# A change to a kernel

A Trainium2 kernel in Tile for eight cores. Each change is traced through the code before it is run; then its result is given, and at the end why.

## The inputs

From the reference program:

~~~python
kernel_name = 'mk_xattn_seq_d1_seqx_r4_59430a'
~~~

The reference program's inputs, by name, type and shape, before any split over the cores:

~~~text
x: bfloat16 [32, 128, 512]
ctx_2048: bfloat16 [32, 128, 512]
mask_1x1xSxS2_fc1: bfloat16 [1, 1, 128, 128]
mask_Bx1xSxS2_ff1: bfloat16 [32, 1, 128, 128]
L0_xattn_ln1_s: bfloat16 [512]
L0_xattn_ln1_b: bfloat16 [512]
L0_xattn_w_qkv: bfloat16 [512, 1536]
L0_xattn_b_qkv: bfloat16 [1536]
L0_xattn_w_ao: bfloat16 [512, 512]
L0_xattn_b_ao: bfloat16 [512]
L0_xattn_ln2_s: bfloat16 [512]
L0_xattn_ln2_b: bfloat16 [512]
L0_xattn_w_q: bfloat16 [512, 512]
L0_xattn_b_q: bfloat16 [512]
L0_xattn_w_kv: bfloat16 [512, 1024]
L0_xattn_b_kv: bfloat16 [1024]
L0_xattn_w_co: bfloat16 [512, 512]
L0_xattn_b_co: bfloat16 [512]
L0_xattn_ln3_s: bfloat16 [512]
L0_xattn_ln3_b: bfloat16 [512]
L0_xattn_w1: bfloat16 [512, 2048]
L0_xattn_b1: bfloat16 [2048]
L0_xattn_w2: bfloat16 [2048, 512]
L0_xattn_b2: bfloat16 [512]
~~~

## The kernel

This version passes the check below.

~~~python
import concourse.bass as bass
import concourse.tile as tile
from concourse import mybir
from concourse.masks import make_identity
from concourse.replica_groups import get_dma_mask_from_physical, logical_to_physical_core_id
F32 = mybir.dt.float32
BF = mybir.dt.bfloat16
A = mybir.AluOpType
AF = mybir.ActivationFunctionType
P = 128
H = 512
NH = 16
HD = 32
NB = 4
C4 = 4
EPS = 1e-5
SHIFT = 10000.0
INV = 1.0 / (HD ** 0.5)
SEQ = [('b', 0), ('b', 1), ('b', 2), ('b', 3), ('c', 0), ('c', 1), ('c', 2), ('d', (0,)), ('c', 3), ('d', (1,)), ('d', (2,)), ('d', (3,))]
PIECES = [[(0, H)], [(0, H)], [(0, H)], [(0, H // 2), (H // 2, H)]]
DMA_T = {('b', 2), ('d', 3), ('c', 3), ('b', 1), ('c', 2), ('b', 0), ('d', 1), ('b', 3), ('a', 3)}
MM_BANKS = 6
KEEP = 0.6
EVAC = 5.0
BIAS = {('dpre', (1, 2)): 5.9, ('mlp1', (1, 2)): -10.9, ('mlp1', (0, 1)): -17.6, ('cpre', 2): -129.4, ('dpre', (0, 1)): 2.8, ('mlp2', (2,)): 5.7,
        ('mlp2', (0, 1)): -4.1, ('load', 'sv'): -107.2, ('vec_table', 1): -41.5, ('enc_v', 1): -42.8, ('a', 3): -15.9, ('load', 'sq'): -55.6,
        ('enc_T', 0): -40.7, ('load', ('enc', 2)): -33.4, ('fold_bias', 'ao'): 3.1, ('enc_T', 2): 51.2, ('mlp2', (3,)): 6.3, ('dpre', (3,)): -0.4,
        ('load', 'ck'): -34.4, ('b_', 3): -6.0, ('a', 0): 37.9, ('load', 'sk'): -18.7, ('cpre', 0): 7.8, ('a', 1): 4.3,
        ('cpre', 1): -4.0, ('enc_v', 3): -9.3, ('mlp1', (1,)): 7.8, ('b_', 2): -2.2, ('enc_T', 1): 6.2, ('enc_k', 0): 18.1,
        ('c_', 1): 0.5, ('mlp1', (2,)): -9.0, ('c_', 3): -19.2, ('dpre', (2,)): 3.2, ('enc_k', 3): -5.2, ('c_', 2): -6.0,
        ('load', ('x', 1)): 8.8, ('enc_v', 2): -4.3, ('c_', 0): -5.2, ('fold_bias', 'co'): -13.3, ('enc_T', 3): -13.2, ('mlp1', (3,)): 20.0,
        ('enc_v', 0): -20.2, ('cpre', 3): 7.7, ('load', ('x', 2)): 3.8, ('enc_k', 1): 2.2, ('mlp2', (0,)): -13.7, ('load', ('enc', 0)): 2.3,
        ('load', ('enc', 1)): -4.3, ('a', 2): 2.1, ('b_', 0): 21.8, ('mlp1', (0,)): -26.8}
ENGINE = {('v', 0): 'DVE', ('enc_v', 1): 'ACT', ('sum', 'b_', 0): 'ACT', ('ke', 2): 'DVE', ('a', 2): 'ACT', ('q2e', 0): 'ACT',
        ('a', 0): 'ACT', ('b_', 2): 'DVE', ('ke', 1): 'DVE', ('b_', 0): 'ACT', ('d', 1): 'DVE', ('cpre', 0): 'ACT',
        ('v', 2): 'ACT', ('cpre', 3): 'ACT', ('xn', 'ln2_s', 2): 'ACT', ('v', 3): 'ACT', ('sum', 'b_', 3): 'ACT', ('sub', 'b_', 1): 1,
        ('xn', 'ln3_s', 0): 'ACT', ('sum', 'b_', 2): 'ACT', ('ke', 0): 'DVE', ('sub', 'c_', 2): 3, ('c_', 3): 'DVE', ('sub', 'b_', 3): 4,
        ('ke', 3): 'DVE', ('qe', 1): 'DVE', ('b_', 1): 'DVE', ('xn', 'ln3_s', 2): 'ACT', ('d', 3): 'ACT', ('enc_v', 0): 'DVE',
        ('sum', 'c_', 2): 'ACT', ('a', 1): 'DVE'}
_SH = ("core_a", "core_b", "hbm")
def input_shard_spec():
    return {
        "x": (_SH, None, None),
        "ctx_2048": (_SH, None, None),
        "mask_Bx1xSxS2_ff1": (_SH, None, None, None),
    }
ROWS = [[("L0_xattn_ln1_s", 4), ("L0_xattn_ln1_b", 4), ("L0_xattn_b_qkv", 12)],
        [("L0_xattn_ln2_s", 4), ("L0_xattn_ln2_b", 4), ("L0_xattn_ln3_s", 4), ("L0_xattn_ln3_b", 4), ("L0_xattn_b_q", 4),
         ("L0_xattn_b_kv", 8), ("L0_xattn_b1", 16)]]
class _Buf:
    def __init__(self, tag, bufs, make):
        self.tag, self.bufs, self.make = tag, bufs, make
        self.users, self.tile, self.given = [], None, False
class _Op:
    __slots__ = ("eng", "cost", "fn", "deps", "allocs", "prio", "start", "end", "left", "succ", "lat", "room")
class _Plan:
    def __init__(self):
        self.ops, self.last_w, self.readers = [], {}, {}
        self.tag = None
    def add(self, eng, cost, fn, rd=(), wr=(), after=(), lat=0.0):
        op = _Op()
        op.eng, op.cost, op.fn, op.prio, op.start, op.lat = eng, cost, fn, (BIAS.get(self.tag, 0.0), len(self.ops)), None, lat
        op.room = None
        deps, op.allocs = set(after), []
        for k in (*rd, *wr):
            b = k[0] if isinstance(k, tuple) and isinstance(k[0], _Buf) else k
            if isinstance(b, _Buf):
                if b not in op.allocs:
                    op.allocs.append(b)
                    b.users.append(op)
        for k in rd:
            deps.update(self.last_w.get(k, ()))
            self.readers.setdefault(k, []).append(op)
        for k in wr:
            deps.update(self.last_w.get(k, ()))
            deps.update(self.readers.pop(k, ()))
            self.last_w[k] = [op]
        deps.discard(op)
        op.deps = deps
        self.ops.append(op)
        return op
    def rank(self):
        waiting = {op: 0 for op in self.ops}
        for op in self.ops:
            for d in op.deps:
                waiting[d] += 1
        level = {op: 0.0 for op in self.ops}
        todo = [op for op in self.ops if not waiting[op]]
        while todo:
            op = todo.pop()
            level[op] += op.cost + (op.lat + 1.9 if op.lat else 0.0)
            op.prio = (-level[op] - op.prio[0] - (EVAC if op.eng != "PE" and any(b.tag == "mm" for b in op.allocs) else 0.0), op.prio[1])
            for d in op.deps:
                level[d] = max(level[d], level[op] + (0.2 if d.eng != op.eng else 0.0))
                waiting[d] -= 1
                if not waiting[d]:
                    todo.append(d)
    @staticmethod
    def room(banks, op):
        out = []
        for k, b in enumerate(banks):
            if b is None:
                out.append((0.0, k))
            elif all(u.start is not None for u in b.users):
                out.append((max(u.end + (0.0 if u.eng == op.eng else 0.2) for u in b.users), k))
        return sorted(out)
    def emit(self, filler):
        self.rank()
        free, given, order = {}, {}, []
        dma_free = 0.0
        banks = [None] * 8
        for op in self.ops:
            op.succ = []
        for op in self.ops:
            op.left = len(op.deps)
            for d in op.deps:
                d.succ.append(op)
        ready = [op for op in self.ops if not op.left]
        while ready:
            best = {}
            held = sum(b is not None and b.tag == "mm" and any(u.start is None for u in b.users) for b in banks)
            cap = 4 if any(len(op.allocs) > 3 and op.allocs[-1].tag == "S" for op in ready) else MM_BANKS
            for op in ready:
                t = free.get(op.eng, 0.0)
                blocked = False
                banks_wanted = 0
                for d in op.deps:
                    t = max(t, d.end if d.eng == op.eng else d.end + 0.2)
                for b in op.allocs:
                    if b.given:
                        continue
                    if not b.bufs:
                        banks_wanted += 1
                        if b.tag == "mm" and any(d.start is None for u in b.users for d in u.deps if d not in b.users):
                            blocked = True
                            break
                        continue
                    g = given.get(b.tag, [])
                    if len(g) >= b.bufs:
                        for u in g[-b.bufs].users:
                            if u.start is None:
                                blocked = True
                                break
                            t = max(t, u.end + (0.0 if u.eng == op.eng else 0.2))
                    if blocked:
                        break
                if blocked:
                    continue
                if banks_wanted:
                    room = self.room(banks, op)
                    if len(room) < banks_wanted or banks_wanted == 1 and held >= cap:
                        continue
                    t = max(t, room[banks_wanted - 1][0])
                best.setdefault(op.eng, []).append((t, op))
            assert best, "no operation can run"
            pick = None
            for eng, cand in best.items():
                t0 = max(min(t for t, _ in cand), free.get(eng, 0.0))
                t, op = min(((t, op) for t, op in cand if t <= t0 + 0.03), key=lambda c: c[1].prio)
                if pick is None or t < pick[0]:
                    pick = (t, op)
            t, op = pick
            new = [b for b in op.allocs if not b.given and not b.bufs]
            for b, (_, k) in zip(new, self.room(banks, op)):
                banks[k], b.bank = b, k
                op.room = _ if op.room is None else min(op.room, _)
            op.start = t
            free[op.eng] = t + op.cost
            op.end = t + op.cost
            if op.lat:
                dma_free = max(dma_free, t + 1.1) + op.lat
                op.end = dma_free + 0.95
            for b in op.allocs:
                if not b.given:
                    b.given = True
                    given.setdefault(b.tag, []).append(b)
            order.append(op)
            ready.remove(op)
            for n in op.succ:
                n.left -= 1
                if not n.left:
                    ready.append(n)
        assert len(order) == len(self.ops)
        order.sort(key=lambda o: o.start)
        idle = 0.0
        for op in order:
            if op.eng == "PE":
                if op.room is not None and op.start > 3.0:
                    n = int(KEEP * (op.start - max(idle, op.room)) / 0.27)
                    if n > 0:
                        filler([b for b in op.allocs if not b.bufs][0].bank, n)
                idle = op.end
            for b in op.allocs:
                b.tile = b.tile or (b.make() if b.bufs else b.make(b.bank))
            op.fn()
def kernel(tc, ins, outs):
    nc = tc.nc
    x_d, e_d = ins["x"], ins["ctx_2048"]
    W = {k[len("L0_xattn_"):]: v for k, v in ins.items() if k.startswith("L0_xattn_")}
    out_d = outs[0]
    import contextlib
    with contextlib.ExitStack() as es:
        const = es.enter_context(tc.tile_pool(name="const", bufs=1))
        work = es.enter_context(tc.tile_pool(name="work", bufs=2))
        psum = es.enter_context(tc.tile_pool(name="psum", bufs=1, space=bass.MemoryType.PSUM))
        plan = _Plan()
        add = plan.add
        COL = 0.53e-3
        def buf(tag, shape, dtype, bufs):
            return _Buf(tag, bufs, lambda: work.tile(shape, dtype, name=tag, bufs=bufs))
        def mm(shape=(P, H), dtype=F32):
            return _Buf("mm", 0, lambda k: psum.tile(list(shape), dtype, name=f"bank{k}"))
        ident = const.tile([P, P], BF, name="ident")
        mhalf = const.tile([P, 1], F32, name="mhalf")
        hund = const.tile([P, H], BF, name="hund")
        sv1 = [const.tile([P, NH, HD + 1], BF, name=f"sv{b}") for b in range(NB)]
        cv1 = [const.tile([P, NH, HD + 1], BF, name=f"cv{b}") for b in range(NB)]
        add("Pool", 0.6, lambda: make_identity(nc, ident[:]), wr=["ident"])
        add("Pool", 0.1, lambda: nc.gpsimd.memset(mhalf[:], -0.5), wr=["mhalf"])
        share = const.tile([P, H], BF, name="share")
        add("DVE", 0.6, lambda: nc.vector.memset(hund[:], 100.0), wr=["hund"])
        add("DVE", 0.6, lambda: nc.vector.memset(share[:], SHIFT / HD / 100.0), wr=["share"])
        primer = const.tile([P, 1], F32, name="primer")
        add("ACT", 1.5, lambda: nc.scalar.activation(out=primer[:], in_=hund[:, 0:1], func=AF.Exp, scale=-1.0), rd=["hund"], wr=["primer"])
        def ones():
            for t in (*sv1, *cv1):
                nc.vector.memset(t[:, :, HD:HD + 1], 1.0)
        add("DVE", 0.2, ones, wr=["ones"])
        def warm(bank=0, n=8):
            wps = psum.tile([P, H], F32, name=f"bank{bank}")
            for i in range(n):
                nc.tensor.matmul(wps[:], lhsT=hund[:, 0:P], rhs=hund[:], start=True, stop=True)
        add("PE", 3.4, warm, rd=["hund"])
        xt = const.tile([P, NB, H], BF, name="xt")
        enc = const.tile([P, NB, H], BF, name="enc")
        encT = const.tile([P, C4, NB, P], BF, name="encT")
        off = {}
        vrows = []
        for k, rows in enumerate(ROWS):
            n_rows = sum(n for _, n in rows)
            vrows.append((const.tile([n_rows, P], BF, name=f"vrow{k}"), const.tile([P, n_rows], F32, name=f"vcol{k}"), n_rows))
            r = 0
            for name, n in rows:
                off[name[len("L0_xattn_"):]] = (k, r)
                r += n
        def col(name, i, n=1):
            k, o = off[name]
            return vrows[k][1][:, o + i:o + i + n]
        def row_load(k, name, n, q):
            r = off[name[len("L0_xattn_"):]][1]
            q.dma_start(out=vrows[k][0][r:r + n, :], in_=ins[name].rearrange("(n p) -> n p", p=P))
        def load(mb, fn, key, eng="SP", cost=0.4, after=()):
            tag, plan.tag = plan.tag, ("load", key)
            add(eng, cost, fn, wr=[key], lat=mb * 3.15, after=after)
            plan.tag = tag
        late = []
        def x_load(b):
            load(0.125, lambda: nc.sync.dma_start(out=xt[:, b, :], in_=x_d[b]), ("x", b))
        x_load(0)
        for name, n in ROWS[0]:
            load(0.01, lambda name=name, n=n: row_load(0, name, n, nc.sync), name)
        w_t = {}
        def w_load(key, name, lo, c0, c1, kc, n):
            t = w_t.get(key)
            if t is None:
                t = w_t[key] = const.tile([P, kc, n], BF, name="w_" + key)
            src = W[name].rearrange("(c p) n -> p c n", p=P)
            return t, src
        def w_piece(key, name, lo=0, after=()):
            t, src = w_load(key, name, lo, 0, C4, C4, H)
            load(0.5, lambda: nc.sync.dma_start(out=t[:], in_=src[:, :, lo:lo + H]), key, after=after)
        def w1_piece(i, after=()):
            t, src = w_load("w1", "w1", 0, 0, C4, C4, 4 * H)
            load(0.5, lambda: nc.sync.dma_start(out=t[:, :, i * H:(i + 1) * H], in_=src[:, :, i * H:(i + 1) * H]), ("w1", i), after=after)
        def w2_piece(i, after=()):
            t, src = w_load("w2", "w2", 0, 0, C4, 16, H)
            load(0.5, lambda: nc.sync.dma_start(out=t[:, 4 * i:4 * i + 4, :], in_=src[:, 4 * i:4 * i + 4, :]), ("w2", i), after=after)
        for b in range(NB):
            load(0.125, lambda b=b: nc.sync.dma_start(out=enc[:, b, :], in_=e_d[b]), ("enc", b))
        w_piece("ck", "w_kv", 0)
        w_piece("sq", "w_qkv", 0)
        w_piece("sk", "w_qkv", H)
        x_load(1)
        w_piece("sv", "w_qkv", 2 * H)
        x_load(2)
        x_load(3)
        w_piece("cv", "w_kv", H)
        w_piece("ao", "w_ao")
        mself = const.tile([P, P], BF, name="mself")
        mcross = const.tile([P, NB, P], BF, name="mcross")
        bcast = {}
        def bcast_load(name):
            t = bcast[name] = const.tile([P, H], BF, name=name + "_bc")
            load(0.12, lambda: nc.gpsimd.dma_start(out=t[:], in_=W[name][:].unsqueeze(0).to_broadcast([P, H])), name + "_bc", "Pool", 0.6)
        bq = {n: const.tile([P, 4], F32, name=n + "_s") for n in ("b_qkv", "b_q")}
        def vec_table(k, bname):
            vrow, vcol, n_rows = vrows[k]
            t = mm((P, n_rows), BF)
            add("PE", 0.1, lambda: nc.tensor.transpose(t.tile[:], vrow[:], ident[0:n_rows, 0:n_rows]),
                rd=["ident"] + [name for name, _ in ROWS[k]], wr=[t])
            def fin():
                nc.vector.tensor_copy(vcol[:], t.tile[:])
                nc.vector.tensor_single_scalar(out=bq[bname][:], in_=col(bname, 0, 4), scalar=INV, op=A.mult)
            add("DVE", 0.3, fin, rd=[t], wr=[f"vcol{k}"])
        def layernorm_T(b, src, src_key, names, vk, dst, dst_key, dma, eng):
            mv, st, rs = buf("mv", [P, 2], F32, 4), buf("st", [P, 6], F32, 4), buf("rs", [P, 1], F32, 4)
            xn = buf("xn", [P, H], BF, 2)
            def stats():
                nc.vector.bn_stats(st.tile[:], src())
                nc.vector.bn_aggr(mv.tile[:], st.tile[:])
            add("DVE", 0.75, stats, rd=[src_key], wr=[st, mv])
            def rstd():
                nc.gpsimd.tensor_scalar(out=rs.tile[:], in0=mv.tile[:, 1:2], scalar1=EPS, scalar2=1.0, op0=A.add, op1=A.mult)
                nc.gpsimd.tensor_tensor(out=rs.tile[:], in0=rs.tile[:], in1=mhalf[:], op=A.pow)
            add("Pool", 0.75, rstd, rd=[mv, "mhalf"], wr=[rs])
            if ENGINE.get(("xn", names[0], b), "DVE") == "DVE":
                add("DVE", 0.33, lambda: nc.vector.tensor_scalar(out=xn.tile[:], in0=src(), scalar1=mv.tile[:, 0:1], scalar2=rs.tile[:],
                                                                 op0=A.subtract, op1=A.mult), rd=[src_key, mv, rs], wr=[xn])
            else:
                nb = buf("nb", [P, 1], F32, 4)
                add("Pool", 0.25, lambda: nc.gpsimd.tensor_scalar(out=nb.tile[:], in0=mv.tile[:, 0:1], scalar1=rs.tile[:], scalar2=-1.0,
                                                                 op0=A.mult, op1=A.mult), rd=[mv, rs], wr=[nb])
                add("ACT", 0.72, lambda: nc.scalar.activation(out=xn.tile[:], in_=src(), func=AF.Identity, bias=nb.tile[:], scale=rs.tile[:]),
                    rd=[src_key, rs, nb], wr=[xn])
            if dma:
                pt = buf("lnraw", [P, C4, P], BF, 2)
                add("SP", 1.15, lambda: nc.sync.dma_start_transpose(pt.tile[:], xn.tile[:]), rd=[xn], wr=[pt], lat=0.45)
            else:
                pt = mm((P, C4, P), BF)
                def tr():
                    for c in range(C4):
                        nc.tensor.transpose(pt.tile[:, c, :], xn.tile[:, c * P:(c + 1) * P], ident[:])
                add("PE", 4 * P * COL, tr, rd=[xn, "ident"], wr=[pt])
            def gb():
                for c in range(C4):
                    if eng == "DVE":
                        nc.vector.tensor_scalar(out=dst(c), in0=pt.tile[:, c, :], scalar1=col(names[0], c), scalar2=col(names[1], c),
                                                op0=A.mult, op1=A.add)
                    else:
                        nc.scalar.activation(out=dst(c), in_=pt.tile[:, c, :], func=AF.Identity, bias=col(names[1], c), scale=col(names[0], c))
            add(eng, 1.05 if eng == "DVE" else 1.4, gb, rd=[pt, vk], wr=[dst_key])
        def proj_T(out, w, w_key, lhs, lhs_keys, evac):
            ps = mm((P, C4, P))
            def mms():
                for j in range(4):
                    for c in range(C4):
                        nc.tensor.matmul(ps.tile[:, j, :], lhsT=w_t[w][:, c, j * P:(j + 1) * P], rhs=lhs(c), start=(c == 0), stop=(c == C4 - 1))
            add("PE", 16 * P * COL, mms, rd=[w, *lhs_keys], wr=[ps])
            if evac[0] == "q" and evac[3] == "DVE":
                def ev():
                    nc.vector.scalar_tensor_tensor(out=out.tile[:], in0=ps.tile[:], scalar=INV,
                                                   in1=bq[evac[1]][:].unsqueeze(2).to_broadcast([P, C4, P]), op0=A.mult, op1=A.add)
                add("DVE", 0.65, ev, rd=[ps, evac[2]], wr=[out])
            elif evac[3] == "DVE":
                add("DVE", 0.65, lambda: nc.vector.tensor_tensor(out=out.tile[:], in0=ps.tile[:], in1=col(evac[1], 4, 4).unsqueeze(2).to_broadcast([P, C4, P]),
                                                                 op=A.add), rd=[ps, evac[2]], wr=[out])
            else:
                def ev():
                    for j in range(4):
                        bias, scale = (bq[evac[1]][:, j:j + 1], INV) if evac[0] == "q" else (col(evac[1], 4 + j), 1.0)
                        nc.scalar.activation(out=out.tile[:, j, :], in_=ps.tile[:, j, :], func=AF.Identity, bias=bias, scale=scale)
                add("ACT", 1.0, ev, rd=[ps, evac[2]], wr=[out])
        def proj_V(dst, dst_key, w, lhs, lhs_keys, eng):
            ps = mm()
            def mms():
                for c in range(C4):
                    nc.tensor.matmul(ps.tile[:], lhsT=lhs(c), rhs=w_t[w][:, c, :], start=(c == 0), stop=(c == C4 - 1))
            add("PE", 4 * H * COL, mms, rd=[w, *lhs_keys], wr=[ps])
            def ev():
                src = ps.tile[:].rearrange("p (h d) -> p h d", d=HD)
                if eng == "ACT":
                    nc.scalar.copy(dst[:, :, 0:HD], src)
                else:
                    nc.vector.tensor_copy(dst[:, :, 0:HD], src)
            add(eng, 0.55, ev, rd=[ps, "ones"], wr=[dst_key])
        def fold_bias(name, dst, dst_key, bname, lo, w, b, vk):
            bvb = buf("bvb", [P, C4, P], BF, 1)
            add("DVE", 0.35, lambda: nc.vector.tensor_copy(bvb.tile[:], col(bname, lo, C4).unsqueeze(2).to_broadcast([P, C4, P])),
                rd=[vk], wr=[bvb])
            ps = mm()
            def mms():
                for c in range(C4):
                    nc.tensor.matmul(ps.tile[:], lhsT=bvb.tile[:, c, :], rhs=w_t[w][:, c, :], start=(c == 0), stop=(c == C4 - 1))
            add("PE", 4 * H * COL, mms, rd=[bvb, w], wr=[ps])
            add("DVE", 0.6, lambda: nc.vector.tensor_tensor(out=dst[:], in0=ps.tile[:], in1=bcast[b][:], op=A.add), rd=[ps, b + "_bc"], wr=[dst_key])
        table = {"exp": [], "gelu": [], "scores": []}
        def attention(qT, q_key, kT, k_keys, v1, v_key, mask, mask_key, w, dst, resid, dma):
            exp_after = table["gelu"]
            pool = {1: (0,), 2: (0, 2), 3: (0, 1, 2), 4: (0, 1, 2, 3)}[ENGINE.get(("sub", *plan.tag), 2)]
            S = [_Buf("S", 0, lambda k: psum.tile([P, 4, P], F32, name=f"bank{k}")) for g in range(4)]
            def scores():
                for g in range(4):
                    nc.tensor.matmul(S[g].tile[:].rearrange("p c k -> p (c k)"), lhsT=hund[32 * g:32 * g + 32, 0:P], rhs=share[32 * g:32 * g + 32, :],
                                     start=True, stop=False, tile_position=(32 * g, 0), skip_group_check=True)
                for c in range(4):
                    for g in range(4):
                        nc.tensor.matmul(S[g].tile[:, c, :], lhsT=qT(g, c), rhs=kT(g, c), start=False, stop=(c == 3),
                                         tile_position=(32 * g, 0), skip_group_check=True)
            table["scores"] = [add("PE", 0.8, scores, rd=["hund", "share", q_key, *k_keys], wr=S, after=table["scores"])]
            nm, mx = buf("nm", [P, 16], F32, 2), buf("mx", [P, 16], F32, 2)
            Pt, PT = buf("Pt", [P, 4, 4, P], BF, 2), buf("PT", [P, 4, 4, P], BF, 2)
            for g in range(4):
                T = buf("T", [P, 4, P], F32, 4)
                def masked(g=g, T=T):
                    for c in range(4):
                        hh = 4 * g + c
                        nc.vector.tensor_tensor_reduce(out=T.tile[:, c, :], in0=S[g].tile[:, c, :], in1=mask, op0=A.mult, op1=A.max,
                                                       scale=1.0, scalar=-3e38, accum_out=mx.tile[:, hh:hh + 1])
                    if g not in pool:
                        nc.vector.tensor_single_scalar(out=nm.tile[:, 4 * g:4 * g + 4], in_=mx.tile[:, 4 * g:4 * g + 4], scalar=-1.0, op=A.mult)
                add("DVE", 0.85 + 0.08 * (g not in pool), masked, rd=[S[g], mask_key], wr=[T, (mx, g), (nm, g)])
                if g in pool:
                    add("Pool", 1.0, lambda g=g, T=T: nc.gpsimd.tensor_tensor(
                        out=T.tile[:], in0=T.tile[:], in1=mx.tile[:, 4 * g:4 * g + 4].unsqueeze(2).to_broadcast([P, 4, P]), op=A.subtract),
                        rd=[(mx, g)], wr=[T])
                    e = add("ACT", 0.53 + (1.3 if exp_after and not table["exp"] else 0.0), lambda g=g, T=T: nc.scalar.activation(out=Pt.tile[:, g], in_=T.tile[:], func=AF.Exp, scale=1.0),
                            rd=[T], wr=[(Pt, g)], after=exp_after)
                else:
                    def ex(g=g, T=T):
                        for c in range(4):
                            hh = 4 * g + c
                            nc.scalar.activation(out=Pt.tile[:, g, c, :], in_=T.tile[:, c, :], func=AF.Exp, bias=nm.tile[:, hh:hh + 1], scale=1.0)
                    e = add("ACT", 1.18 + (1.3 if exp_after and not table["exp"] else 0.0), ex, rd=[T, (nm, g)], wr=[(Pt, g)], after=exp_after)
                table["exp"].append(e)
                if g % 2 == 1:
                    tr = add("SP", 1.15, lambda g=g: nc.sync.dma_start_transpose(PT.tile[:, g - 1:g + 1].rearrange("p g c q -> p (g c) q"),
                                                                           Pt.tile[:, g - 1:g + 1].rearrange("p g c q -> p (g c q)")),
                        rd=[(Pt, g - 1), (Pt, g)], wr=[(PT, g // 2)], lat=0.9)
                    if late:
                        late.pop(0)([tr])
            ctx = buf("ctx", [P, H], BF, 2)
            for gp in range(2):
                o, rec = mm((P, 8, HD + 1)), buf("rec", [P, 8], F32, 4)
                def pv(gp=gp, o=o):
                    for i in range(8):
                        g, c = 2 * gp + i // 4, i % 4
                        nc.tensor.matmul(o.tile[:, i, :], lhsT=PT.tile[:, g, c, :], rhs=v1[:, 4 * c + g, :], start=True, stop=True)
                add("PE", 0.4, pv, rd=[(PT, gp), v_key], wr=[o])
                def norm(gp=gp, o=o, rec=rec):
                    ctx_v = ctx.tile[:].rearrange("p (c g d) -> p g c d", c=4, g=4)
                    nc.vector.reciprocal(rec.tile[:], o.tile[:, :, HD])
                    nc.vector.tensor_tensor(out=ctx_v[:, 2 * gp:2 * gp + 2], in0=o.tile[:, :, 0:HD].rearrange("p (g c) d -> p g c d", g=2),
                                            in1=rec.tile[:].rearrange("p (g c) -> p g c", g=2).unsqueeze(3).to_broadcast([P, 2, 4, HD]), op=A.mult)
                add("DVE", 0.66, norm, rd=[o], wr=[(ctx, gp), rec])
            ctxT = buf("ctxT", [P, C4, P], BF, 2)
            if dma:
                add("SP", 1.15, lambda: nc.sync.dma_start_transpose(ctxT.tile[:], ctx.tile[:]), rd=[(ctx, 0), (ctx, 1)], wr=[ctxT], lat=0.45)
            else:
                pt = mm((P, C4, P), BF)
                def tr():
                    for c in range(C4):
                        nc.tensor.transpose(pt.tile[:, c, :], ctx.tile[:, c * P:(c + 1) * P], ident[:])
                add("PE", 4 * P * COL, tr, rd=[(ctx, 0), (ctx, 1), "ident"], wr=[pt])
                if on("ACT") == "ACT":
                    add("ACT", 0.5, lambda: nc.scalar.copy(ctxT.tile[:], pt.tile[:]), rd=[pt], wr=[ctxT])
                else:
                    add("DVE", 0.4, lambda: nc.vector.tensor_copy(ctxT.tile[:], pt.tile[:]), rd=[pt], wr=[ctxT])
            ps = mm()
            def mms():
                for c in range(C4):
                    nc.tensor.matmul(ps.tile[:], lhsT=ctxT.tile[:, c, :], rhs=w_t[w][:, c, :], start=(c == 0), stop=(c == C4 - 1))
            add("PE", 4 * H * COL, mms, rd=[ctxT, w], wr=[ps])
            if ENGINE.get(("sum", *plan.tag), "DVE") == "DVE":
                add("DVE", 0.62, lambda: nc.vector.tensor_tensor(out=dst.tile[:], in0=ps.tile[:], in1=resid.tile[:], op=A.add), rd=[ps, resid], wr=[dst])
            else:
                add("ACT", 0.6, lambda: nc.scalar.copy(dst.tile[:], ps.tile[:]), rd=[ps], wr=[dst])
                add("Pool", 1.1, lambda: nc.gpsimd.tensor_tensor(out=dst.tile[:], in0=dst.tile[:], in1=resid.tile[:], op=A.add), rd=[resid], wr=[dst])
        ckT = const.tile([P, C4, NB, P], BF, name="ckT")
        mine = const.tile([P, NB, H], BF, name="mine")
        every = const.tile([P, 7, NB * H], BF, name="every")
        bias_ao = const.tile([P, H], F32, name="bias_ao")
        bias_co = const.tile([P, H], F32, name="bias_co")
        qT, kT, xb, x1, q2, x2, lnT3, xb3 = ({} for _ in range(8))
        def enc_T(b):
            pt = mm((P, C4, P), BF)
            def tr():
                for c in range(C4):
                    nc.tensor.transpose(pt.tile[:, c, :], enc[:, b, c * P:(c + 1) * P], ident[:])
            add("PE", 0.45, tr, rd=[("enc", b), "ident"], wr=[pt])
            if b % 2:
                add("ACT", 0.5, lambda: nc.scalar.copy(encT[:, :, b, :], pt.tile[:]), rd=[pt], wr=[("encT", b)])
            else:
                add("DVE", 0.4, lambda: nc.vector.tensor_copy(encT[:, :, b, :], pt.tile[:]), rd=[pt], wr=[("encT", b)])
        def enc_k(j):
            ps = mm()
            def mms():
                for c in range(C4):
                    nc.tensor.matmul(ps.tile[:], lhsT=w_t["ck"][:, c, j * P:(j + 1) * P], rhs=encT[:, c].rearrange("p b t -> p (b t)"),
                                     start=(c == 0), stop=(c == C4 - 1))
            add("PE", 4 * H * COL, mms, rd=["ck"] + [("encT", b) for b in range(NB)], wr=[ps])
            add("ACT", 0.58, lambda: nc.scalar.activation(out=ckT[:, j].rearrange("p b t -> p (b t)"), in_=ps.tile[:], func=AF.Identity,
                                                          bias=col("b_kv", j), scale=1.0), rd=[ps, "vcol1"], wr=[("ckT", j)])
        def enc_v(b):
            proj_V(cv1[b], ("cv1", b), "cv", lambda c: encT[:, c, b, :], [("encT", b)], on("DVE"))
        def a(b):
            lnT = buf("lnT", [P, C4, P], BF, 3)
            layernorm_T(b, lambda: xt[:, b, :], ("x", b), ("ln1_s", "ln1_b"), "vcol0", lambda c: lnT.tile[:, c, :], lnT, ("a", b) in DMA_T, on("DVE" if b == 0 else "ACT"))
            keys = [lnT]
            qT[b], kT[b] = buf("qT", [P, C4, P], BF, 3), buf("kT", [P, C4, P], BF, 3)
            proj_T(qT[b], "sq", None, lambda c: lnT.tile[:, c, :], keys, ("q", "b_qkv", "vcol0", ENGINE.get(("qe", b), "DVE")))
            proj_T(kT[b], "sk", None, lambda c: lnT.tile[:, c, :], keys, ("k", "b_qkv", "vcol0", ENGINE.get(("ke", b), "ACT")))
            proj_V(sv1[b], ("sv1", b), "sv", lambda c: lnT.tile[:, c, :], keys, ENGINE.get(("v", b), "ACT"))
        def b_(b):
            xb[b] = buf("xb", [P, H], F32, 4)
            x1[b] = buf("x1", [P, H], F32, 5)
            add("Pool", 1.1, lambda: nc.gpsimd.tensor_tensor(out=xb[b].tile[:], in0=xt[:, b, :], in1=bias_ao[:], op=A.add),
                rd=[("x", b), "bias_ao"], wr=[xb[b]])
            sl = lambda t, g, c: t.tile[32 * g:32 * g + 32, c, :]
            attention(lambda g, c: sl(qT[b], g, c), qT[b], lambda g, c: sl(kT[b], g, c), [kT[b]], sv1[b], ("sv1", b),
                             mself[:], "mself", "ao", x1[b], xb[b], ("b", b) in DMA_T)
        def cpre(b):
            lnT = buf("lnT", [P, C4, P], BF, 3)
            layernorm_T(b, lambda: x1[b].tile[:], x1[b], ("ln2_s", "ln2_b"), "vcol1", lambda c: lnT.tile[:, c, :], lnT, ("q", b) in DMA_T, on("ACT"))
            q2[b] = buf("qT", [P, C4, P], BF, 3)
            proj_T(q2[b], "q", None, lambda c: lnT.tile[:, c, :], [lnT], ("q", "b_q", "vcol1", ENGINE.get(("q2e", b), "DVE")))
        def c_(b):
            r = buf("xb", [P, H], F32, 4)
            x2[b] = buf("x1", [P, H], F32, 5)
            add("Pool", 1.1, lambda: nc.gpsimd.tensor_tensor(out=r.tile[:], in0=x1[b].tile[:], in1=bias_co[:], op=A.add),
                rd=[x1[b], "bias_co"], wr=[r])
            k_keys = [("ckT", j) for j in range(4)]
            attention(lambda g, c: q2[b].tile[32 * g:32 * g + 32, c, :], q2[b], lambda g, c: ckT[32 * g:32 * g + 32, c, b, :], k_keys,
                          cv1[b], ("cv1", b), mcross[:, b, :], "mcross", "co", x2[b], r, ("c", b) in DMA_T)
        def dpre(g):
            n = len(g)
            lnT3[g] = buf(f"lnT3_{n}", [P, C4, n, P], BF, 2 if n == 1 else 1)
            for i, b in enumerate(g):
                layernorm_T(b, lambda b=b: x2[b].tile[:], x2[b], ("ln3_s", "ln3_b"), "vcol1", lambda c, i=i: lnT3[g].tile[:, c, i, :], (lnT3[g], i), ("d", b) in DMA_T, ENGINE.get(("d", b), "ACT"))
                xb3[b] = buf("xb", [P, H], F32, 4)
                if (g, b) == (SEQ[-1][1], g[-1]):
                    add("Pool", 1.2, lambda: nc.gpsimd.memset(every[0:1, 0, 0:1], 0.0), wr=["every"], after=[o for o in plan.ops if o.eng == "Pool"])
                add("Pool", 1.1, lambda b=b: nc.gpsimd.tensor_tensor(out=xb3[b].tile[:], in0=x2[b].tile[:], in1=bcast["b2"][:], op=A.add),
                    rd=[x2[b], "b2_bc", "every"], wr=[xb3[b]])
        hT = {}
        def mlp1(g):
            n = len(g)
            per = 4 // n
            hT[g] = buf(f"hT_{n}", [P, 16, n * P], BF, 2 if all(len(x[1]) == 1 for x in SEQ if x[0] == "d") else 1)
            gelus = []
            for jj in range(16 // per):
                ps = mm((P, per, n * P))
                def mms(ps=ps, jj=jj):
                    for k in range(per):
                        j = per * jj + k
                        for c in range(C4):
                            nc.tensor.matmul(ps.tile[:, k, :], lhsT=w_t["w1"][:, c, j * P:(j + 1) * P],
                                             rhs=lnT3[g].tile[:, c].rearrange("p b t -> p (b t)"), start=(c == 0), stop=(c == C4 - 1))
                add("PE", 4 * H * COL, mms, rd=[("w1", per * jj // 4)] + [(lnT3[g], i) for i in range(n)], wr=[ps])
                def gl(ps=ps, jj=jj):
                    for k in range(per):
                        j = per * jj + k
                        nc.scalar.activation(out=hT[g].tile[:, j, :], in_=ps.tile[:, k, :], func=AF.Gelu_apprx_tanh, bias=col("b1", j), scale=1.0)
                gelus.append(add("ACT", per * (0.15 + 0.1 * n) + (1.3 if jj == 0 else 0), gl, rd=[ps, "vcol1"],
                                 wr=[(hT[g], per * jj + k) for k in range(per)], after=table["exp"]))
            table["gelu"] = table["gelu"] + gelus if not table["exp"] else gelus
            table["exp"] = []
        def mlp2(g):
            last = ()
            for i, b in enumerate(g):
                for lo, hi in PIECES[b]:
                    n = hi - lo
                    ps = mm((P, n))
                    for q in range(4):
                        def mms(q=q, ps=ps, i=i, lo=lo, hi=hi):
                            for c in range(4 * q, 4 * q + 4):
                                nc.tensor.matmul(ps.tile[:], lhsT=hT[g].tile[:, c, i * P:(i + 1) * P], rhs=w_t["w2"][:, c, lo:hi], start=(c == 0), stop=(c == 15))
                        op = add("PE", 4 * n * COL, mms, rd=[("w2", q)] + [(hT[g], 4 * q + k) for k in range(4)], wr=[ps], after=last)
                    last = [op]
                    add("DVE", 0.1 + n * 1.04e-3, lambda b=b, ps=ps, lo=lo, hi=hi: nc.vector.tensor_tensor(
                        out=mine[:, b, lo:hi], in0=ps.tile[:], in1=xb3[b].tile[:, lo:hi], op=A.add), rd=[ps, xb3[b]], wr=[("mine", b, lo)])
        def stage(f, *args):
            plan.tag = (f.__name__, args[0])
            return f(*args)
        def on(default):
            return ENGINE.get(plan.tag, default)
        stage(vec_table, 0, "b_qkv")
        stage(a, 0)
        load(0.05, lambda: nc.gpsimd.dma_start(out=mself[:], in_=ins["mask_1x1xSxS2_fc1"][0, 0]), "mself", "Pool", 0.6)
        for name, n in ROWS[1]:
            load(0.01, lambda name=name, n=n: row_load(1, name, n, nc.gpsimd), name, "Pool", 0.55)
        bcast_load("b_ao")
        for b in range(NB):
            stage(enc_T, b)
        stage(vec_table, 1, "b_q")
        w_load("q", "w_q", 0, 0, C4, C4, H)
        w_load("co", "w_co", 0, 0, C4, C4, H)
        w_load("w1", "w1", 0, 0, C4, C4, 4 * H)
        w_load("w2", "w2", 0, 0, C4, 16, H)
        late.append(lambda t: w_piece("q", "w_q", 0, t))
        late.append(lambda t: w_piece("co", "w_co", 0, t))
        for i in range(4):
            late.append(lambda t, i=i: w1_piece(i, t))
        for i in range(4):
            late.append(lambda t, i=i: w2_piece(i, t))
        load(0.12, lambda: nc.gpsimd.dma_start(out=mcross[:], in_=ins["mask_Bx1xSxS2_ff1"].rearrange("b o q k -> q (b o) k")), "mcross", "Pool", 0.8)
        bcast_load("b_co")
        bcast_load("b2")
        stage(fold_bias, "ao", bias_ao, "bias_ao", "b_qkv", 8, "ao", "b_ao", "vcol0")
        crossed = False
        for name, arg in SEQ:
            if name == "b":
                if arg:
                    stage(a, arg)
                stage(b_, arg)
            elif name == "c":
                if not crossed:
                    crossed = True
                    for j in range(4):
                        stage(enc_k, j)
                    stage(fold_bias, "co", bias_co, "bias_co", "b_kv", 4, "co", "b_co", "vcol1")
                stage(enc_v, arg)
                stage(cpre, arg)
                stage(c_, arg)
            else:
                stage(dpre, arg)
                stage(mlp1, arg)
                stage(mlp2, arg)
        with tc.manual_schedule():
            plan.emit(warm)
        pieces = [(b, lo, hi) for b in range(NB) for lo, hi in PIECES[b]]
        with tc.collective(replica_groups=[list(range(8))], shared_outs=[every[:]], sems=len(pieces)) as cc:
            for arm in tc.SwitchCoreId([mybir.EngineType.Pool, mybir.EngineType.SP], n=128):
                me = arm.logical % 8
                root_phys = logical_to_physical_core_id(arm.logical - me)
                masks = {}
                for r in range(1, 8):
                    masks[r] = get_dma_mask_from_physical(logical_to_physical_core_id(arm.logical - me + r), root_phys)
                if me == 0:
                    cc.wait_entry_barrier(synchronizes=[every[:]])
                    for k, (b, lo, hi) in enumerate(pieces):
                        cc.wait_inc(cc.sems[k], sum(bin(m).count("1") for m in masks.values()), acquire=[every[:, :, b * H + lo:b * H + hi]])
                    for b, lo, hi in pieces:
                        if b == 0 or b == NB - 1:
                            for bb in range(NB - 1) if b == 0 else (b,):
                                nc.sync.dma_start(out=out_d[bb, :, lo:hi], in_=mine[:, bb, lo:hi])
                        nc.sync.dma_start(out=out_d[4 + b:32:4, :, lo:hi].rearrange("r p f -> p r f"), in_=every[:, :, b * H + lo:b * H + hi])
                else:
                    for k, (b, lo, hi) in enumerate(pieces):
                        cc.remote_dma(every[:, me - 1, b * H + lo:b * H + hi], mine[:, b, lo:hi], remote_sem=cc.sems[k],
                                      pid=root_phys % 8, routing_id=arm.pa.rid, dma_engine_mask=masks[me])
~~~

## The check

Each version is built for the chip and then run in the instruction-level simulator with its race detector on. The run must end, and the outputs must be finite and agree with the reference within bounds. A version can fail by a data race, a semaphore race, a deadlock, NaN or inf, wrong values, a read of memory that it has not written, or a refusal by the build. The simulator fills memory that was never written with NaN and refuses most reads of bytes that still belong to an earlier tile. Tile gives a tile its slot at its first write; tiles of one tag take their slots in the order in which the code first writes them, while other ready work may be reordered; a deadlock over slots is found when the kernel is built.

## Change 1, to the kernel above

~~~diff
--- before.py
+++ after.py
@@ -18,25 +18,24 @@
 INV = 1.0 / (HD ** 0.5)
 SEQ = [('b', 0), ('b', 1), ('b', 2), ('b', 3), ('c', 0), ('c', 1), ('c', 2), ('d', (0,)), ('c', 3), ('d', (1,)), ('d', (2,)), ('d', (3,))]
 PIECES = [[(0, H)], [(0, H)], [(0, H)], [(0, H // 2), (H // 2, H)]]
-DMA_T = {('b', 2), ('d', 3), ('c', 3), ('b', 1), ('c', 2), ('b', 0), ('d', 1), ('b', 3), ('a', 3)}
+DMA_T = {('b', 0), ('c', 2), ('q', 1), ('c', 0), ('a', 3), ('c', 1), ('b', 1)}
 MM_BANKS = 6
 KEEP = 0.6
 EVAC = 5.0
-BIAS = {('dpre', (1, 2)): 5.9, ('mlp1', (1, 2)): -10.9, ('mlp1', (0, 1)): -17.6, ('cpre', 2): -129.4, ('dpre', (0, 1)): 2.8, ('mlp2', (2,)): 5.7,
-        ('mlp2', (0, 1)): -4.1, ('load', 'sv'): -107.2, ('vec_table', 1): -41.5, ('enc_v', 1): -42.8, ('a', 3): -15.9, ('load', 'sq'): -55.6,
-        ('enc_T', 0): -40.7, ('load', ('enc', 2)): -33.4, ('fold_bias', 'ao'): 3.1, ('enc_T', 2): 51.2, ('mlp2', (3,)): 6.3, ('dpre', (3,)): -0.4,
-        ('load', 'ck'): -34.4, ('b_', 3): -6.0, ('a', 0): 37.9, ('load', 'sk'): -18.7, ('cpre', 0): 7.8, ('a', 1): 4.3,
-        ('cpre', 1): -4.0, ('enc_v', 3): -9.3, ('mlp1', (1,)): 7.8, ('b_', 2): -2.2, ('enc_T', 1): 6.2, ('enc_k', 0): 18.1,
-        ('c_', 1): 0.5, ('mlp1', (2,)): -9.0, ('c_', 3): -19.2, ('dpre', (2,)): 3.2, ('enc_k', 3): -5.2, ('c_', 2): -6.0,
-        ('load', ('x', 1)): 8.8, ('enc_v', 2): -4.3, ('c_', 0): -5.2, ('fold_bias', 'co'): -13.3, ('enc_T', 3): -13.2, ('mlp1', (3,)): 20.0,
-        ('enc_v', 0): -20.2, ('cpre', 3): 7.7, ('load', ('x', 2)): 3.8, ('enc_k', 1): 2.2, ('mlp2', (0,)): -13.7, ('load', ('enc', 0)): 2.3,
-        ('load', ('enc', 1)): -4.3, ('a', 2): 2.1, ('b_', 0): 21.8, ('mlp1', (0,)): -26.8}
-ENGINE = {('v', 0): 'DVE', ('enc_v', 1): 'ACT', ('sum', 'b_', 0): 'ACT', ('ke', 2): 'DVE', ('a', 2): 'ACT', ('q2e', 0): 'ACT',
-        ('a', 0): 'ACT', ('b_', 2): 'DVE', ('ke', 1): 'DVE', ('b_', 0): 'ACT', ('d', 1): 'DVE', ('cpre', 0): 'ACT',
-        ('v', 2): 'ACT', ('cpre', 3): 'ACT', ('xn', 'ln2_s', 2): 'ACT', ('v', 3): 'ACT', ('sum', 'b_', 3): 'ACT', ('sub', 'b_', 1): 1,
-        ('xn', 'ln3_s', 0): 'ACT', ('sum', 'b_', 2): 'ACT', ('ke', 0): 'DVE', ('sub', 'c_', 2): 3, ('c_', 3): 'DVE', ('sub', 'b_', 3): 4,
-        ('ke', 3): 'DVE', ('qe', 1): 'DVE', ('b_', 1): 'DVE', ('xn', 'ln3_s', 2): 'ACT', ('d', 3): 'ACT', ('enc_v', 0): 'DVE',
-        ('sum', 'c_', 2): 'ACT', ('a', 1): 'DVE'}
+BIAS = {('mlp2', (2, 3)): 28.0, ('b_', 0): 35.3, ('mlp2', (1, 2)): -23.0, ('mlp1', (1, 2)): 12.6, ('dpre', (1, 2)): -16.0, ('mlp1', (2, 3)): -25.1,
+        ('enc_v', 0): -49.8, ('dpre', (2, 3)): -6.0, ('dpre', (0, 1)): 13.1, ('mlp1', (0, 1)): 6.8, ('enc_T', 2): -13.0, ('load', ('enc', 3)): -50.6,
+        ('mlp1', (1,)): -52.2, ('load', ('x', 3)): -4.5, ('cpre', 0): 13.6, ('fold_bias', 'co'): -11.1, ('c_', 2): -4.3, ('c_', 3): -9.7,
+        ('enc_T', 1): -8.9, ('load', 'sv'): -12.0, ('enc_T', 0): -25.1, ('cpre', 3): -0.5, ('load', ('x', 1)): -1.4, ('load', ('enc', 1)): -11.3,
+        ('c_', 1): 9.8, ('dpre', (1,)): 34.9, ('load', 'sq'): -16.0, ('mlp1', (0,)): 14.9, ('mlp2', (0,)): -0.5, ('load', ('enc', 0)): 20.1,
+        ('load', 'ao'): 36.1, ('cpre', 1): 17.4, ('b_', 1): -6.5, ('mlp1', (3,)): 2.9, ('fold_bias', 'ao'): -10.9, ('dpre', (0,)): 19.0,
+        ('a', 0): -7.8, ('enc_k', 3): 24.6, ('cpre', 2): 1.5, ('mlp2', (2,)): -0.5, ('load', ('enc', 2)): -10.7, ('enc_v', 1): 1.0,
+        ('load', 'sk'): -17.5, ('enc_T', 3): 1.3, ('load', 'ck'): -2.2, ('enc_v', 2): 12.0, ('b_', 2): 4.1, ('mlp1', (2,)): 13.8,
+        ('enc_k', 2): 10.0, ('enc_v', 3): 3.6, ('enc_k', 0): -5.5}
+ENGINE = {('enc_v', 3): 'DVE', ('c_', 1): 'DVE', ('c_', 3): 'DVE', ('v', 1): 'ACT', ('c_', 0): 'DVE', ('cpre', 3): 'DVE',
+        ('b_', 3): 'ACT', ('cpre', 1): 'ACT', ('sub', 'b_', 3): 4, ('qe', 0): 'ACT', ('v', 3): 'DVE', ('ke', 1): 'ACT',
+        ('a', 3): 'DVE', ('sub', 'b_', 1): 4, ('q2e', 2): 'DVE', ('sub', 'c_', 2): 4, ('sum', 'c_', 3): 'ACT', ('sum', 'b_', 2): 'ACT',
+        ('xn', 'ln3_s', 3): 'ACT', ('a', 1): 'ACT', ('d', 3): 'ACT', ('a', 0): 'DVE', ('sum', 'c_', 2): 'ACT', ('xn', 'ln3_s', 0): 'ACT',
+        ('q2e', 3): 'ACT', ('d', 1): 'ACT', ('qe', 3): 'DVE', ('c_', 2): 'DVE', ('sub', 'b_', 0): 4, ('b_', 0): 'DVE'}
 _SH = ("core_a", "core_b", "hbm")
 def input_shard_spec():
     return {
@@ -289,9 +288,9 @@
         mself = const.tile([P, P], BF, name="mself")
         mcross = const.tile([P, NB, P], BF, name="mcross")
         bcast = {}
-        def bcast_load(name):
+        def bcast_load(name, lo=0):
             t = bcast[name] = const.tile([P, H], BF, name=name + "_bc")
-            load(0.12, lambda: nc.gpsimd.dma_start(out=t[:], in_=W[name][:].unsqueeze(0).to_broadcast([P, H])), name + "_bc", "Pool", 0.6)
+            load(0.12, lambda: nc.gpsimd.dma_start(out=t[:], in_=W[name][lo:lo + H].unsqueeze(0).to_broadcast([P, H])), name + "_bc", "Pool", 0.6)
         bq = {n: const.tile([P, 4], F32, name=n + "_s") for n in ("b_qkv", "b_q")}
         def vec_table(k, bname):
             vrow, vcol, n_rows = vrows[k]
@@ -360,29 +359,20 @@
                         bias, scale = (bq[evac[1]][:, j:j + 1], INV) if evac[0] == "q" else (col(evac[1], 4 + j), 1.0)
                         nc.scalar.activation(out=out.tile[:, j, :], in_=ps.tile[:, j, :], func=AF.Identity, bias=bias, scale=scale)
                 add("ACT", 1.0, ev, rd=[ps, evac[2]], wr=[out])
-        def proj_V(dst, dst_key, w, lhs, lhs_keys, eng):
+        def proj_V(dst, dst_key, w, lhs, lhs_keys, eng, bias):
             ps = mm()
             def mms():
                 for c in range(C4):
                     nc.tensor.matmul(ps.tile[:], lhsT=lhs(c), rhs=w_t[w][:, c, :], start=(c == 0), stop=(c == C4 - 1))
             add("PE", 4 * H * COL, mms, rd=[w, *lhs_keys], wr=[ps])
-            def ev():
-                src = ps.tile[:].rearrange("p (h d) -> p h d", d=HD)
-                if eng == "ACT":
-                    nc.scalar.copy(dst[:, :, 0:HD], src)
-                else:
-                    nc.vector.tensor_copy(dst[:, :, 0:HD], src)
-            add(eng, 0.55, ev, rd=[ps, "ones"], wr=[dst_key])
-        def fold_bias(name, dst, dst_key, bname, lo, w, b, vk):
-            bvb = buf("bvb", [P, C4, P], BF, 1)
-            add("DVE", 0.35, lambda: nc.vector.tensor_copy(bvb.tile[:], col(bname, lo, C4).unsqueeze(2).to_broadcast([P, C4, P])),
-                rd=[vk], wr=[bvb])
-            ps = mm()
-            def mms():
-                for c in range(C4):
-                    nc.tensor.matmul(ps.tile[:], lhsT=bvb.tile[:, c, :], rhs=w_t[w][:, c, :], start=(c == 0), stop=(c == C4 - 1))
-            add("PE", 4 * H * COL, mms, rd=[bvb, w], wr=[ps])
-            add("DVE", 0.6, lambda: nc.vector.tensor_tensor(out=dst[:], in0=ps.tile[:], in1=bcast[b][:], op=A.add), rd=[ps, b + "_bc"], wr=[dst_key])
+            split = lambda t: t[:].rearrange("p (h d) -> p h d", d=HD)
+            if eng == "ACT":
+                add("ACT", 0.55, lambda: nc.scalar.copy(dst[:, :, 0:HD], split(ps.tile)), rd=[ps, "ones"], wr=[dst_key])
+                add("Pool", 1.1, lambda: nc.gpsimd.tensor_tensor(out=dst[:, :, 0:HD], in0=dst[:, :, 0:HD], in1=split(bcast[bias]), op=A.add),
+                    rd=[bias + "_bc"], wr=[dst_key])
+            else:
+                add("DVE", 0.62, lambda: nc.vector.tensor_tensor(out=dst[:, :, 0:HD], in0=split(ps.tile), in1=split(bcast[bias]), op=A.add),
+                    rd=[ps, "ones", bias + "_bc"], wr=[dst_key])
         table = {"exp": [], "gelu": [], "scores": []}
         def attention(qT, q_key, kT, k_keys, v1, v_key, mask, mask_key, w, dst, resid, dma):
             exp_after = table["gelu"]
@@ -468,8 +458,6 @@
         ckT = const.tile([P, C4, NB, P], BF, name="ckT")
         mine = const.tile([P, NB, H], BF, name="mine")
         every = const.tile([P, 7, NB * H], BF, name="every")
-        bias_ao = const.tile([P, H], F32, name="bias_ao")
-        bias_co = const.tile([P, H], F32, name="bias_co")
         qT, kT, xb, x1, q2, x2, lnT3, xb3 = ({} for _ in range(8))
         def enc_T(b):
             pt = mm((P, C4, P), BF)
@@ -491,7 +479,7 @@
             add("ACT", 0.58, lambda: nc.scalar.activation(out=ckT[:, j].rearrange("p b t -> p (b t)"), in_=ps.tile[:], func=AF.Identity,
                                                           bias=col("b_kv", j), scale=1.0), rd=[ps, "vcol1"], wr=[("ckT", j)])
         def enc_v(b):
-            proj_V(cv1[b], ("cv1", b), "cv", lambda c: encT[:, c, b, :], [("encT", b)], on("DVE"))
+            proj_V(cv1[b], ("cv1", b), "cv", lambda c: encT[:, c, b, :], [("encT", b)], on("DVE"), "b_kv")
         def a(b):
             lnT = buf("lnT", [P, C4, P], BF, 3)
             layernorm_T(b, lambda: xt[:, b, :], ("x", b), ("ln1_s", "ln1_b"), "vcol0", lambda c: lnT.tile[:, c, :], lnT, ("a", b) in DMA_T, on("DVE" if b == 0 else "ACT"))
@@ -499,12 +487,12 @@
             qT[b], kT[b] = buf("qT", [P, C4, P], BF, 3), buf("kT", [P, C4, P], BF, 3)
             proj_T(qT[b], "sq", None, lambda c: lnT.tile[:, c, :], keys, ("q", "b_qkv", "vcol0", ENGINE.get(("qe", b), "DVE")))
             proj_T(kT[b], "sk", None, lambda c: lnT.tile[:, c, :], keys, ("k", "b_qkv", "vcol0", ENGINE.get(("ke", b), "ACT")))
-            proj_V(sv1[b], ("sv1", b), "sv", lambda c: lnT.tile[:, c, :], keys, ENGINE.get(("v", b), "ACT"))
+            proj_V(sv1[b], ("sv1", b), "sv", lambda c: lnT.tile[:, c, :], keys, ENGINE.get(("v", b), "ACT"), "b_qkv")
         def b_(b):
             xb[b] = buf("xb", [P, H], F32, 4)
             x1[b] = buf("x1", [P, H], F32, 5)
-            add("Pool", 1.1, lambda: nc.gpsimd.tensor_tensor(out=xb[b].tile[:], in0=xt[:, b, :], in1=bias_ao[:], op=A.add),
-                rd=[("x", b), "bias_ao"], wr=[xb[b]])
+            add("Pool", 1.1, lambda: nc.gpsimd.tensor_tensor(out=xb[b].tile[:], in0=xt[:, b, :], in1=bcast["b_ao"][:], op=A.add),
+                rd=[("x", b), "b_ao_bc"], wr=[xb[b]])
             sl = lambda t, g, c: t.tile[32 * g:32 * g + 32, c, :]
             attention(lambda g, c: sl(qT[b], g, c), qT[b], lambda g, c: sl(kT[b], g, c), [kT[b]], sv1[b], ("sv1", b),
                              mself[:], "mself", "ao", x1[b], xb[b], ("b", b) in DMA_T)
@@ -516,8 +504,8 @@
         def c_(b):
             r = buf("xb", [P, H], F32, 4)
             x2[b] = buf("x1", [P, H], F32, 5)
-            add("Pool", 1.1, lambda: nc.gpsimd.tensor_tensor(out=r.tile[:], in0=x1[b].tile[:], in1=bias_co[:], op=A.add),
-                rd=[x1[b], "bias_co"], wr=[r])
+            add("Pool", 1.1, lambda: nc.gpsimd.tensor_tensor(out=r.tile[:], in0=x1[b].tile[:], in1=bcast["b_co"][:], op=A.add),
+                rd=[x1[b], "b_co_bc"], wr=[r])
             k_keys = [("ckT", j) for j in range(4)]
             attention(lambda g, c: q2[b].tile[32 * g:32 * g + 32, c, :], q2[b], lambda g, c: ckT[32 * g:32 * g + 32, c, b, :], k_keys,
                           cv1[b], ("cv1", b), mcross[:, b, :], "mcross", "co", x2[b], r, ("c", b) in DMA_T)
@@ -574,6 +562,7 @@
         def on(default):
             return ENGINE.get(plan.tag, default)
         stage(vec_table, 0, "b_qkv")
+        bcast_load("b_qkv", 2 * H)
         stage(a, 0)
         load(0.05, lambda: nc.gpsimd.dma_start(out=mself[:], in_=ins["mask_1x1xSxS2_fc1"][0, 0]), "mself", "Pool", 0.6)
         for name, n in ROWS[1]:
@@ -593,9 +582,9 @@
         for i in range(4):
             late.append(lambda t, i=i: w2_piece(i, t))
         load(0.12, lambda: nc.gpsimd.dma_start(out=mcross[:], in_=ins["mask_Bx1xSxS2_ff1"].rearrange("b o q k -> q (b o) k")), "mcross", "Pool", 0.8)
+        bcast_load("b_kv", H)
         bcast_load("b_co")
         bcast_load("b2")
-        stage(fold_bias, "ao", bias_ao, "bias_ao", "b_qkv", 8, "ao", "b_ao", "vcol0")
         crossed = False
         for name, arg in SEQ:
             if name == "b":
@@ -607,7 +596,6 @@
                     crossed = True
                     for j in range(4):
                         stage(enc_k, j)
-                    stage(fold_bias, "co", bias_co, "bias_co", "b_kv", 4, "co", "b_co", "vcol1")
                 stage(enc_v, arg)
                 stage(cpre, arg)
                 stage(c_, arg)
~~~

### Trace

1. Hunks in order.
 - Tables: `DMA_T` (drops both `('d', …)` pairs, adds `('q', 1)`, `('c', 0)`, `('c', 1)`), `BIAS` and `ENGINE` replaced; these touch engine choice, transpose path, priorities.
 - `bcast_load(name, lo=0)` slices `W[name][lo:lo + H]`.
 - `proj_V` gains `bias`: either DVE adds it during evacuation, or ACT copies and Pool adds in place. `fold_bias` is removed, with its `bvb` tag and one `mm` bank per call.
 - `bias_ao` and `bias_co` tiles are removed.
 - `enc_v` passes `"b_kv"`, `a` passes `"b_qkv"`; `b_` and `c_` read `bcast["b_ao"]` and `bcast["b_co"]`.
 - New loads `bcast_load("b_qkv", 2 * H)` and `bcast_load("b_kv", H)`; both `fold_bias` stages go.

2. Algebra. The old code computed bv@w + b_out in `fold_bias` and added it to the residual. The new code adds bv to V. The context is divided by `o.tile[:, :, HD]`, the sum of the same probabilities through the ones column, so the weights total 1 and context(V+bv) = context(V)+bv. The mask multiplies scores before the exponential, so that total is unaffected. The following product with `ao` or `co` yields bv@w, and `b_ao` or `b_co` remains in the residual add. Each bias appears once.

3. Offsets. Old `fold_bias` started at column 8 of `b_qkv`: 8*128 = 1024 = 2H, and the slice is [1024:1536] of 12*128 = 1536. For `b_kv` column 4 is 512 = H, slice [512:1024] of 8*128 = 1024. Both are in bounds. The defaults give [0:512] for `b_ao`, `b_co`, `b2`. Element h*32+d of the bias meets V column h*32+d, since `split` uses `"p (h d) -> p h d", d=HD` on both: [128,16,32] each.

4. Do the new names exist before use? `bcast_load("b_qkv", 2 * H)` precedes `stage(a, 0)`, so key `b_qkv_bc` has a `last_w` when `proj_V` is added. `b_kv_bc` is planned before the SEQ loop, hence before `enc_v(0)`. `b_ao_bc` comes before `enc_T`, and `b_co_bc` before the loop. Tile names `b_qkv_bc` and `b_kv_bc` differ from the `b_qkv_s` tiles. `lo`, `t` and `name` are locals of each call, so no lambda sees a later value. `split(ps.tile)` is evaluated inside the lambda, after `emit` has filled `b.tile`.

5. ACT path, `v` for b = 0, 1, 2 (`('v', 1)` explicit, 0 and 2 by default). ACT writes `dst[:, :, 0:HD]` with `wr=[dst_key]`. The Pool add lists only `rd=[bias + "_bc"]`, and in0 is dst: can it run before the copy? `wr=[dst_key]` pulls `last_w[dst_key]`, the ACT op, into deps, then becomes the new last writer, so `pv` with `v_key` waits for Pool. The ones column is set earlier through the ACT op's "ones". Pool touches only SBUF; the Trainium skill's PSUM page bars Pool from PSUM, and `ps` is read by ACT alone. The add uses equal partitions on both sides, so each Pool core handles its own 16 rows. The actual tile accesses also give Tile the RAW and WAW pairs.

6. DVE path: `('v', 3)` and all `enc_v`. One input in PSUM (`ps`), one in SBUF, bf16 SBUF output: the same skill page permits one PSUM tensor input. Deps are `ps`, "ones" and the bias key. No accumulation output is involved.

7. Residual: Pool `tensor_tensor` of `xt[:, b, :]` bf16 and `bcast["b_ao"]` bf16 into F32 `xb`; shapes [128,512]. For `c_`, in0 is F32 `x1` and in1 bf16, the same dtype mixture already used with `b2`. Legal.

8. Removed waits: `fold_bias` carried `vcol0`/`vcol1`, `ao`/`co` and the bias loads. The output projection itself reads key `w`; q and k evacuations still read `vcol0`, `enc_k` still reads `vcol1`. Nothing else took its order through the removed ops.

9. Late weights: `late` holds 10 entries, two popped per attention: b0 gives q, co; b1 and b2 give w1 0–3; b3 and c0 give w2 0–3. `cpre(0)` comes after b0..b3 in SEQ, and d0 after c2, so every reader is planned after its load.

10. New table entries. `('q', 1)` sends `cpre(1)` through `lnraw` and `dma_start_transpose` on SP, like `('a', 3)`; the `lnraw` tag has 2 slots and only two users. All transposes are issued from SP, so they are one stream in the skill's sense. `('sub', …): 4` makes pool (0,1,2,3): `nm` is then never written; is it read? The `else` branch reading `nm` is skipped for every g, so no NaN read. `('xn', 'ln3_s', 3): 'ACT'` adds a Pool `nb` op within `layernorm_T`, planned before the `every` memset, so `after=[o for o in plan.ops if o.eng == "Pool"]` includes it. The new V adds on Pool are earlier too.

11. Slots. Could the new priorities wedge? Scores are chained b0…c3 by `table["scores"]`, and `qT` has 3 slots. A first-write order such as a0, a2, a3, q2[0], a1 would wait in a circle, and the planner would stop at `assert best`. That needs `q2[0]`, which follows the whole of b0's attention and layer norm, to precede `qT[1]`, which needs only x1 and `sq`. `cpre 0` is boosted by 13.6 while `a 1` has none, but `a(1)` sits upstream of the whole scores chain and so has the larger level. Unlikely, though exact times cannot be formed here. `emit` gives a slot only after every user of the earlier tile has started, and sorts by start, so emitted order respects slot release.

12. Space: two bf16 [128,512] tiles add 2 KiB per partition; two F32 tiles (4 KiB) and `bvb` (1 KiB) leave. SBUF shrinks and bank demand falls.

13. Collective tail: `mine`, `every`, `PIECES` and the increments are unaltered; the memset on `every` still follows all earlier Pool ops.

14. Weighing: the riskiest new access is Pool's in-place add on `sv1`, closed by `wr=[dst_key]` taking the ACT copy as a dependency and becoming the writer `pv` waits for. The residual risk is a planner wedge from the retuned priorities. A pass is expected.

Verdict before the run: it passes the check (chance of passing: 90 in 100).

### Result

The version passed the check.

## Why change 1 passed

A near version read memory that it had not written, or went out of bounds:

~~~text
concourse.bass_interp.WorkerFailure: Worker process crashed during simulation: 1 (exit code 1), 2 (exit code 1), 3 (exit code 1), 4 (exit code 1), 5 (exit code 1), 6 (exit code 1), 7 (exit code 1), 8 (exit code 1)
Worker 1 raised RuntimeError: Attempt to read data for sbuf tensor b_qkv_bc_136 (id: 39) accessed memory that's uninitialized
(The other workers' errors are in this exception's `raised`, and on stderr.)
~~~

From that version to this one:

~~~diff
--- before.py
+++ after.py
@@ -19,5 +19,5 @@
 SEQ = [('b', 0), ('b', 1), ('b', 2), ('b', 3), ('c', 0), ('c', 1), ('c', 2), ('d', (0,)), ('c', 3), ('d', (1,)), ('d', (2,)), ('d', (3,))]
 PIECES = [[(0, H)], [(0, H)], [(0, H)], [(0, H // 2), (H // 2, H)]]
-DMA_T = {('b', 1), ('a', 3), ('c', 2), ('b', 0), ('q', 1), ('c', 0), ('c', 1)}
+DMA_T = {('b', 0), ('c', 2), ('q', 1), ('c', 0), ('a', 3), ('c', 1), ('b', 1)}
 MM_BANKS = 6
 KEEP = 0.6
@@ -563,9 +563,9 @@
             return ENGINE.get(plan.tag, default)
         stage(vec_table, 0, "b_qkv")
+        bcast_load("b_qkv", 2 * H)
         stage(a, 0)
         load(0.05, lambda: nc.gpsimd.dma_start(out=mself[:], in_=ins["mask_1x1xSxS2_fc1"][0, 0]), "mself", "Pool", 0.6)
         for name, n in ROWS[1]:
             load(0.01, lambda name=name, n=n: row_load(1, name, n, nc.gpsimd), name, "Pool", 0.55)
-        bcast_load("b_qkv", 2 * H)
         bcast_load("b_ao")
         for b in range(NB):
~~~

Change 1 adds a new reader in `a(0)`. With no entry for `('v', 0)`, `proj_V` takes its ACT branch, and the Pool add reads `bcast[bias]` under `rd=[bias + "_bc"]`.

`add` builds dependencies in planning order: `deps.update(self.last_w.get(k, ()))` finds a writer only if it has already been planned. In this version `bcast_load("b_qkv", 2 * H)` stands before `stage(a, 0)`, so the Pool add depends on the load.

The near version planned that load after `stage(a, 0)`. The key `b_qkv_bc` then had no writer, so the read got no dependency. When the load was added, `deps.update(self.readers.pop(k, ()))` made it wait for that very reader. The lookup of `bcast[bias]` sits inside a lambda that runs at emission, so no missing name stopped the build. The add was therefore emitted before the DMA, and Tile saw a read with no earlier write.

The message says this: `b_qkv_bc_136` "accessed memory that's uninitialized". It names the tensor but not the instruction; that `a(0)` is the reader follows from the code.

`b_kv` is safe for the same reason: its load is planned before the `SEQ` loop that calls `enc_v`. The deciding rule comes from the printed `add`.

On a chip. No chip run of this version is shown, and a pass in the simulator leaves that open.

The trace in hindsight. The forecast was right. Step 4 decided it: `bcast_load("b_qkv", 2 * H)` "precedes `stage(a, 0)`, so key `b_qkv_bc` has a `last_w`". Step 14 still put the greatest risk on the in-place add on `sv1`, while the near version failed on the bias load.

Step 11 is false in two phrases. `qT[1]` "needs only x1 and `sq`": its layer norm and evacuation also need `vcol0`, and that norm needs `mhalf`. `a(1)` lies "upstream of the whole scores chain": the scores of b0 come before b1's and do not need it; it feeds the chain from b1 on.

Step 12's "bank demand falls" is false as well. Two `fold_bias` calls give up one `mm` tile each, but `DMA_T` goes from nine pairs to seven, so two more transposes run on PE into an `mm` tile and the count is unchanged. Step 1 left out that `('b', 2)`, `('b', 3)` and `('c', 3)` are dropped too.

Step 11 left a planner wedge open by estimate; the pass settles that `emit` finishes for these tables.

To carry over. When a change adds a reader of a loaded tile to a planner that takes dependencies in the order of its `add` calls, check that the load is planned before the first such reader; a load planned later is made to wait for that reader.
